# A change to a kernel

A Trainium2 kernel in raw Bass. Each change is traced through the code before it is run; then its result is given, and at the end why.

## The inputs

The reference program's inputs, by name, type and shape:

~~~text
x: float32 [8, 512, 256]
ctx_1024: float32 [8, 64, 256]
mask_BxS2_bf1: bool [8, 64]
mask_Bx1x1xS2_ff1: float32 [8, 1, 1, 64]
mask_SxS2_ik1: int32 [512, 64]
g_xattn: float32 [4]
g_ffn: float32 [4]
L0_xattn_Wq: float32 [256, 256]
L0_xattn_bq: float32 [256]
L0_xattn_Wkv: float32 [256, 512]
L0_xattn_bkv: float32 [512]
L0_xattn_Wo: float32 [256, 256]
L0_xattn_bo: float32 [256]
L0_ffn_gamma_light: float32 [256]
L0_ffn_wq_light: float32 [256, 512]
L0_ffn_wkv_light: float32 [256, 1024]
L0_ffn_wo_light: float32 [512, 256]
L0_ffn_q_routing_token: float32 [256]
L0_ffn_kv_routing_token: float32 [256]
L0_ffn_gamma_heavy: float32 [256]
L0_ffn_wq_heavy: float32 [256, 512]
L0_ffn_wkv_heavy: float32 [1024, 256]
L0_ffn_wo_heavy: float32 [512, 256]
L1_xattn_Wq: float32 [256, 256]
L1_xattn_bq: float32 [256]
L1_xattn_Wk: float32 [256, 256]
L1_xattn_bk: float32 [256]
L1_xattn_Wv: float32 [256, 256]
L1_xattn_bv: float32 [256]
L1_xattn_Wo: float32 [256, 256]
L1_xattn_bo: float32 [256]
L1_ffn_ln_gamma: float32 [256]
L1_ffn_ln_beta: float32 [256]
L1_ffn_fc1_q: int32 [256, 1024]
L1_ffn_fc1_scales: float32 [2, 1024]
L1_ffn_fc1_bias: float32 [1024]
L1_ffn_fc2_q: int32 [1024, 256]
L1_ffn_fc2_scales: float32 [8, 256]
L1_ffn_fc2_bias: float32 [256]
L2_xattn_Wq: float32 [256, 256]
L2_xattn_bq: float32 [256]
L2_xattn_Wk: float32 [256, 256]
L2_xattn_bk: float32 [256]
L2_xattn_Wv: float32 [256, 256]
L2_xattn_bv: float32 [256]
L2_ffn_wf: float32 [256, 256]
L2_ffn_uf: float32 [256, 256]
L2_ffn_bf: float32 [256]
L2_ffn_wi: float32 [256, 256]
L2_ffn_ui: float32 [256, 256]
L2_ffn_bi: float32 [256]
L2_ffn_wc: float32 [256, 256]
L2_ffn_uc: float32 [256, 256]
L2_ffn_bc: float32 [256]
L2_ffn_wo: float32 [256, 256]
L2_ffn_uo: float32 [256, 256]
L2_ffn_bo: float32 [256]
L2_ffn_in_c: float32 [256]
L3_xattn_w_q: float32 [256, 256]
L3_xattn_b_q: float32 [256]
L3_xattn_w_k: float32 [256, 256]
L3_xattn_b_k: float32 [256]
L3_xattn_w_v: float32 [256, 256]
L3_xattn_b_v: float32 [256]
L3_xattn_w_o: float32 [256, 256]
L3_xattn_b_o: float32 [256]
L3_ffn_gate_w: float32 [8, 256]
L3_ffn_rms_w: float32 [256]
L3_ffn_W1: float32 [8, 704, 256]
L3_ffn_W2: float32 [8, 704, 256]
L3_ffn_W3: float32 [8, 256, 704]
~~~

## The kernel

This version passes the check below. Parts that the changes do not touch are left out, as marked.

~~~python
from contextlib import ExitStack
from math import exp
import concourse.bass as bass
from concourse import mybir
import numpy as np
F32 = mybir.dt.float32
BF16 = mybir.dt.bfloat16
I32 = mybir.dt.int32
U8 = mybir.dt.uint8
ALU = mybir.AluOpType
ACT = mybir.ActivationFunctionType
AX_X = mybir.AxisListType.X
P = 128
B, S, D = 8, 512, 256
TB = S // P
NT = B * TB
KD = D // P
# ... lines 18 to 116 left out
def flamingo_kernel(nc, T, out, stages):
    ctx = ExitStack()
    with ctx:
# ... lines 120 to 149 left out
        xnT = sb("xnT", [P, KD, S])
# ... lines 151 to 155 left out
        PS = ctx.enter_context(nc.psum_tensor("PS", [P, 8, 512], F32))
# ... lines 157 to 259 left out
        def act_copy_xnT(act, s, i, banks=(0, 1), dst=xnT):
# ... lines 261 to 264 left out
        env.LN_MARKS, env.PS, env.act_copy_xnT, env.const = LN_MARKS, PS, act_copy_xnT, const
# ... lines 266 to 269 left out
        env.x_updated, env.xn, env.xnT, env.zeros_ready = x_updated, xn, xnT, zeros_ready
# ... lines 271 to 418 left out
    s.sems = {n: sem(f"{s.name}_{n}") for n in (
        "k_psum", "k_ready", "v_psum", "v_ready", "keys", "zeroed", "setup", "q_psum", "q_ready", "swap_psum", "swap_read", "q_roped",
        "scores", "max_ready", "maxT_psum", "maxT_ready", "shifted_psum", "exp_ready", "pv_psum",
        "den_psum", "recip_ready", "o_ready", "y_psum", "biased")}
# ... lines 423 to 449 left out
def xattn_pe(pe, e, s):
    PS, nc = e.PS, e.nc
# ... lines 452 to 478 left out
    def query(b, f):
        pe.wait_ge(s.xnT_ready, KD * (b + 1))
        for k in range(KD):
            last = nc.tensor.matmul(PS[:, BANK_M + f, :], s.wq[:, k, f * P:(f + 1) * P], e.xnT[:, k, :],
# ... lines 483 to 579 left out
        nc.tensor.matmul(out, e.const("before"), m.picked[:, TB * NE:(2 * TB + 1) * NE], start=True, stop=False)
# ... lines 581 to 591 left out
        now, before, old, route, place = turn_of(s, n)
# ... lines 593 to 692 left out
    u.sems = {n: sem(f"{s.name}_unit_{n}") for n in ("summed", "mean", "squared", "scaled", "ready", "product", "dot", "dots")}
# ... lines 694 to 724 left out
def xattn_act(act, order, e, s):
    PS, nc = e.PS, e.nc
# ... lines 727 to 733 left out
    def copy_xnT(b, k):
        act.wait_ge(s.xnT_psum, KD * b + k + 1)
        wait_for(act, s.sems["q_psum"], KD * b)
        nc.scalar.activation(e.xnT[:, k, :], PS[:, BANK_M + k, :], ACT.Copy).then_inc(s.xnT_ready, 1)
# ... lines 738 to 828 left out
        now, before, old, route, place = turn_of(s, n)
# ... lines 830 to 878 left out
    PS = e.PS
# ... lines 880 to 1075 left out
        now, before, old, route, place = turn_of(s, n)
# ... lines 1077 to 1261 left out
        now, before, old, route, place = turn_of(s, n)
# ... lines 1263 to 1305 left out
    s.sems = {n: sem(f"{s.name}_{n}") for n in (
        "setup", "var2_ready", "rstd2_ready", "hn_ready", "up_psum", "y_ready", "down_psum", "residual", "added")}
# ... lines 1308 to 1312 left out
    PS, nc = e.PS, e.nc
# ... lines 1314 to 1367 left out
    PS, nc = e.PS, e.nc
# ... lines 1369 to 1436 left out
    PS = e.PS
# ... lines 1438 to 1524 left out
    s.sems = {n: sem(f"{s.name}_{n}") for n in (
        "k_psum", "k_ready", "qk_psum", "qk_ready", "v_psum", "v_ready", "scores", "shifted_ready",
        "exp_ready", "pT_psum", "pT_ready", "out_psum")}
# ... lines 1528 to 1578 left out
def xattn2_out(pe, e, s, j, bank=0):
# ... lines 1580 to 1663 left out
def xattn2_add(dve, e, s, j, bank=0):
# ... lines 1665 to 1669 left out
def xattn2_last_pe(pe, e, s):
    f, j = s.next, B - 1
    pe.wait_ge(f.weights_loaded, 16 * len(f.loads))
    pe.wait_ge(f.xnT_ready, KD)
    ffn2_gate_of_rows(pe, e, f, 0)
    pe.wait_ge(s.previous.sems["added"], NT)
    ffn2_gate_of_rows(pe, e, f, 2)
    xattn2_turn_rows(pe, e, s, j)
    pe.wait_ge(f.sems["c_ready"], 1)
    ffn2_gate_of_state(pe, e, f, 0)
    xattn2_scores(pe, e, s, j)
    ffn2_gate_of_state(pe, e, f, 2)
    ffn2_own(pe, e, f, 0)
    ffn2_own(pe, e, f, 1)
    xattn2_turn_probs(pe, e, s, j)
    ffn2_own(pe, e, f, 2)
    xattn2_out(pe, e, s, j, bank=4)
    ffn2_own(pe, e, f, 3)
    pe.wait_ge(e.x_updated, f.x_before)
    ffn2_gate_of_rows(pe, e, f, 1)
    pe.wait_ge(f.sems["own_ready"], TB)
    e.pe_transpose_xn(pe, f, 1)
    ffn2_gate_of_state(pe, e, f, 1)
def xattn2_last_act(act, order, e, s):
    f, j = s.next, B - 1
    xattn2_copy_rows(act, e, s, j)
    act.wait_ge(f.weights_loaded, 16 * len(f.loads))
    xattn2_exponentials(act, e, s, j)
    xattn2_copy_probs(act, e, s, j)
    for n, g in enumerate((0, 2, 1)):
        if g == 1:
            e.act_copy_xnT(act, f, 1)
        for m in range(KD):
            act.wait_ge(f.sems["gate_psum"], KD * n + m + 1)
            ffn2_gate(e, f, g, m)
def xattn2_last_dve(dve, order, e, s):
    f, j = s.next, B - 1
    dve.wait_ge(f.weights_loaded, 16 * len(f.loads))
    xattn2_norm(dve, order, e, s, j)
    dve.tensor_copy(f.cT, f.c0.rearrange("p (k o) -> p k o", o=1).broadcast_to([P, KD, S])).then_inc(f.sems["c_ready"], 1)
    xattn2_rows(dve, e, s, j)
    ffn2_variance(dve, order, e, f, 1)
    xattn2_shift(dve, order, e, s, j)
    e.ln_apply(dve, f, 1)
    xattn2_sums(dve, order, e, s, j)
    ffn2_own_rows(dve, e, f, 0, 0)
    ffn2_own_rows(dve, e, f, 0, 1)
    xattn2_add(dve, e, s, j, bank=4)
    ffn2_own_rows(dve, e, f, 0, 2)
    ffn2_own_rows(dve, e, f, 0, 3)
    ffn2_state(dve, order, e, f, 0)
def xattn2_last_pool(pool, order, e, s):
    xattn2_power(pool, e, s, B - 1)
    e.pool_rstd(pool, s.next, 1)
GATES = ("f", "i", "c")
def plan_ffn2(s, T, sem, small):
    s.w.at = s.w.at + 2 * KD * FF
    take = s.w.take
    s.wx = [take(KD, D) for _ in GATES]
    s.wc = [take(KD, D) for _ in GATES]
    s.wo, s.uo = take(KD, D), take(KD, D)
    s.w.at = s.previous.previous.w.at
    s.bg = take(3, KD)
    s.bo, s.c0 = take(D), take(KD)
    for g, n in enumerate(GATES):
        s.loads.append((s.wx[g], T[f"L2_ffn_w{n}"].rearrange("p (k n) -> p k n", k=KD)))
        s.loads.append((s.wc[g], T[f"L2_ffn_u{n}"].rearrange("p (k n) -> p k n", k=KD)))
        s.loads.append((s.bg[:, g, :], T[f"L2_ffn_b{n}"]))
    s.loads += [(s.wo, T["L2_ffn_wo"].rearrange("p (k n) -> p k n", k=KD)),
                (s.uo, T["L2_ffn_uo"].rearrange("p (k n) -> p k n", k=KD)),
                (s.bo, T["L2_ffn_bo"].broadcast_to([P, D])), (s.c0, T["L2_ffn_in_c"])]
    take = s.a.take
    s.cT = take(KD, S)
    s.gates = take(3, KD, S)
    s.a.at = s.a.end - (NT + TB) * D
    s.own = take(NT, D)
    s.last = take(TB, D)
    s.var_ready, s.rstd_ready, s.ln_ready, s.xnT_psum, s.xnT_ready = (
        s.own_sem(f"{s.name}_own_{n}") for n in ("var_ready", "rstd_ready", "ln_ready", "xnT_psum", "xnT_ready"))
    s.sems = {n: s.own_sem(f"{s.name}_{n}") for n in (
        "gate_psum", "gate_ready", "c_ready", "own_psum", "own_ready", "last_psum", "last_ready", "sum_ready", "pool_sum", "tanh_ready")}
# ... lines 1751 to 1761 stand in the diff
            last = e.nc.tensor.matmul(e.PS[:, 2 + KD * g + m, :], s.wc[g][:, k, m * P:(m + 1) * P], s.cT[:, k, :],
                                      start=False, stop=k == KD - 1)
        last.then_inc(s.sems["gate_psum"], 1)
def ffn2_own(pe, e, s, t):
    for k in range(KD):
        last = e.nc.tensor.matmul(e.PS[:, t // 2, (t % 2) * D:(t % 2 + 1) * D], e.xnT[:, k, t * P:(t + 1) * P],
                                  s.wo[:, k, :], start=k == 0, stop=k == KD - 1)
    last.then_inc(s.sems["own_psum"], 1)
def ffn2_pe(pe, e, s):
    PS, nc = e.PS, e.nc
# ... lines 1772 to 1780 stand in the diff
        for g in range(3):
            ffn2_gate_of_state(pe, e, s, g)
            if g == 1:
                pe.wait_ge(s.sems["own_ready"], TB * (i + 1))
                e.pe_transpose_xn(pe, s, i + 1)
    pe.wait_ge(s.sems["c_ready"], B + 1)
    for t in range(TB):
        for k in range(KD):
            last = nc.tensor.matmul(PS[:, 2 + t // 2, (t % 2) * D:(t % 2 + 1) * D], s.cT[:, k, t * P:(t + 1) * P],
                                    s.uo[:, k, :], start=k == 0, stop=k == KD - 1)
    last.then_inc(s.sems["last_psum"], 1)
def ffn2_gate(e, s, g, m):
    e.nc.scalar.activation(s.gates[:, g, m, :], e.PS[:, 2 + KD * g + m, :], ACT.Tanh if g == 2 else ACT.Sigmoid,
                           bias=s.bg[:, g, m:m + 1]).then_inc(s.sems["gate_ready"], 1)
def ffn2_act(act, order, e, s):
    NG = 3 * KD
    with act.Fori(1, B) as i:
        act.wait_ge(s.sems["c_ready"], i + 1)
        for g in range(3):
            for m in range(KD):
                act.wait_ge(s.sems["gate_psum"], NG * i + KD * g + m + 1)
                ffn2_gate(e, s, g, m)
            if g == 1:
                e.act_copy_xnT(act, s, i + 1)
SUMS_ON_DVE = 2
def tail_tanh(act, e, f, b):
    if b < SUMS_ON_DVE:
        act.wait_ge(f.sems["sum_ready"], b + 1)
    else:
        act.wait_ge(f.sems["pool_sum"], b - SUMS_ON_DVE + 1)
    own = f.own[:, b * TB:(b + 1) * TB, :]
    e.nc.scalar.activation(own, own, ACT.Tanh).then_inc(f.sems["tanh_ready"], 1)
def tail_sum(dve, e, f, b):
    own = f.own[:, b * TB:(b + 1) * TB, :]
    if b == 0:
        last = e.PS[:, 2:4, :].rearrange("p b (t d) -> p (b t) d", d=D)
        dve.wait_ge(f.sems["own_ready"], NT)
        dve.wait_ge(f.sems["last_psum"], 1)
        dve.tensor_tensor(own, last, own, ALU.add).then_inc(f.sems["sum_ready"], 1)
        dve.tensor_copy(f.last, last).then_inc(f.sems["last_ready"], 1)
    else:
        dve.wait_ge(f.sems["last_ready"], 1)
        dve.tensor_tensor(own, own, f.last, ALU.add).then_inc(f.sems["sum_ready"], 1)
def tail_sum_on_pool(pool, e, f, b):
    pool.wait_ge(f.sems["own_ready"], NT)
    pool.wait_ge(f.sems["last_ready"], 1)
    own = f.own[:, b * TB:(b + 1) * TB, :]
    e.nc.gpsimd.tensor_tensor(own, own, f.last, ALU.add).then_inc(f.sems["pool_sum"], 1)
def tail_add(dve, e, f, b):
    dve.wait_ge(f.sems["tanh_ready"], b + 1)
    tiles = e.x_all[:, b * TB:(b + 1) * TB, :]
    dve.scalar_tensor_tensor(tiles, f.own[:, b * TB:(b + 1) * TB, :], f.gate, tiles, ALU.mult, ALU.add).then_inc(e.x_updated, TB)
def ffn2_variance(dve, order, e, s, i):
    for t in range(TB):
        e.ln_stats(dve, order, i, t)
    e.ln_variance(dve, order, s)
def ffn2_own_rows(dve, e, s, i, t):
    dve.wait_ge(s.sems["own_psum"], TB * i + 2 * (t // 2) + 2)
    dve.tensor_tensor(s.own[:, i * TB + t, :], e.PS[:, t // 2, (t % 2) * D:(t % 2 + 1) * D], s.bo, ALU.add)\
        .then_inc(s.sems["own_ready"], 1)
def ffn2_state(dve, order, e, s, i):
    NG = 3 * KD
    dve.wait_ge(s.sems["gate_ready"], NG * i + 2 * KD)
    dve.wait_ge(s.sems["c_ready"], i + 1)
    dve.wait_ge(s.sems["gate_psum"], NG * (i + 1))
    order.mark(dve.tensor_tensor(s.cT, s.cT, s.gates[:, 0, :, :], ALU.mult))
    dve.wait_ge(s.sems["gate_ready"], NG * (i + 1))
    order.mark(dve.tensor_tensor(s.gates[:, 1, :, :], s.gates[:, 1, :, :], s.gates[:, 2, :, :], ALU.mult))
    order.settle()
    dve.tensor_tensor(s.cT, s.cT, s.gates[:, 1, :, :], ALU.add).then_inc(s.sems["c_ready"], 1)
def ffn2_dve(dve, order, e, s):
    with dve.Fori(1, B) as i:
        order.turn(i, e.LN_MARKS + 2, first=1)
        for t in range(TB):
            ffn2_own_rows(dve, e, s, i, t)
        e.dve_layernorm(dve, order, s, i + 1)
        ffn2_state(dve, order, e, s, i)
    order.end(B)
def ffn2_pool(pool, order, e, s):
    with pool.Fori(1, B) as i:
# ... lines 1861 to 1890 left out
    m.sems = {n: sem(f"{s.name}_{n}") for n in (
        "norm_var", "norm_rstd", "norm_ready", "y_ready", "residual", "yT_psum", "yT_ready", "lr_psum", "lr_ready",
        "xn_shift", "diff_ready", "ratio_ready", "share_ready", "picked", "ranks_psum", "ranks_ready", "slots", "meta_ready")}
# ... lines 1894 to 1924 left out
    s.sems = {n: sem(f"{s.name}_{n}") for n in (
        "tiles_ready", "rowT_psum", "rowT_ready", "up_psum", "gate_psum", "silu_ready", "meta_part", "meta_ready",
        "h_ready", "hT_psum", "hT_ready", "y_psum", "y_copied")}
# ... lines 1928 to 1932 left out
def moe_buffers(e, s):
# ... lines 1934 to 1939 left out
    m.result = e.xnT[:, :, :].rearrange("p k n -> p (k n)").rearrange("p (b d) -> p b d", d=D)
# ... lines 1941 to 1968 left out
    PS, nc = e.PS, e.nc
# ... lines 1970 to 2024 left out
    PS, nc = e.PS, e.nc
# ... lines 2026 to 2072 left out
    PS = e.PS
# ... lines 2074 to 2182 left out
    s.earlier = s.a.take(TB, S)
# ... lines 2184 to 2198 left out
    s.sems = {n: sem(f"{s.name}_{n}") for n in (
        "setup", "sumsq_ready", "rnorm_ready", "unit_ready", "dots_ready", "cd_psum",
        "shifted", "cd_exp", "cd_final", "cd_log", "cd_u", "score_row", "score_psum", "score_ready", "score_stored",
        "scores_spread", "slots_ready",
        "forth_loaded0", "forth_loaded1", "zero_rows", "results_stored", "light_x", "merged")}
# ... lines 2204 to 2212 left out
        p.heavy, p.sems = heavy, {n: sem(f"{s.name}_{part}_{n}") for n in names}
# ... lines 2214 to 2310 left out
def colt_pe(pe, e, s):
    PS, nc = e.PS, e.nc
# ... lines 2313 to 2325 left out
    def keys(p, j):
# ... lines 2327 to 2336 left out
        for k in range(KD):
            last = nc.tensor.matmul(PS[:, BANK[p.heavy, "k", j], :], s.wk[p.heavy][:, k, m * P:(m + 1) * P], e.xnT[:, k, :],
                                    start=k == 0, stop=k == KD - 1)
        last.then_inc(p.sems["k_psum"], 1)
    def values_of_tokens(p, j):
# ... lines 2342 to 2346 left out
        for t in range(TB):
            for k in range(KD):
                last = nc.tensor.matmul(PS[:, BANK[p.heavy, "v", j], t * P:(t + 1) * P], e.xnT[:, k, t * P:(t + 1) * P],
# ... lines 2350 to 2359 left out
    def queries(p, j):
# ... lines 2361 to 2366 left out
        x, wide = (s.hxT, NQ) if p.heavy else (e.xnT, S)
# ... lines 2368 to 2498 left out
def colt_act(act, order, e, s):
    PS, nc = e.PS, e.nc
# ... lines 2501 to 2503 left out
    def copy_xT(p, i):
        for k in range(KD):
            act.wait_ge(p.sems["xT_psum"], KD * (i - 1 if p.heavy else i) + k + 1)
            nc.scalar.activation(e.xnT[:, k, :], PS[:, BANK[p.heavy, "x", KD * i + k], :], ACT.Copy).then_inc(p.sems["xT_ready"], 1)
# ... lines 2508 to 2609 left out
    PS = e.PS
# ... lines 2611 to 2908 left out
~~~

## The check

Each version is built for the chip and then run in the instruction-level simulator with its race detector on. The run must end, and the outputs must be finite and agree with the reference within bounds. A version can fail by a data race, a semaphore race, a deadlock, NaN or inf, wrong values, a read of memory that it has not written, or a refusal by the build. The simulator fills memory that was never written with NaN and refuses most reads of bytes that still belong to an earlier tile.

## Change 1, to the kernel above

~~~diff
--- before.py
+++ after.py
@@ -1751,11 +1751,13 @@
     s.looks_ahead = True
     s.entered = s.previous
     s.pe, s.act, s.dve, s.pool = ffn2_pe, ffn2_act, ffn2_dve, ffn2_pool
+def ffn2_part_of_rows(pe, e, s, g, m):
+    for k in range(KD):
+        e.nc.tensor.matmul(e.PS[:, 2 + KD * g + m, :], s.wx[g][:, k, m * P:(m + 1) * P], e.xnT[:, k, :],
+                           start=k == 0, stop=False)
 def ffn2_gate_of_rows(pe, e, s, g):
     for m in range(KD):
-        for k in range(KD):
-            e.nc.tensor.matmul(e.PS[:, 2 + KD * g + m, :], s.wx[g][:, k, m * P:(m + 1) * P], e.xnT[:, k, :],
-                               start=k == 0, stop=False)
+        ffn2_part_of_rows(pe, e, s, g, m)
 def ffn2_gate_of_state(pe, e, s, g):
     for m in range(KD):
         for k in range(KD):
@@ -1772,9 +1774,10 @@
     NG = 3 * KD
     with pe.Fori(1, B) as i:
         pe.wait_ge(s.xnT_ready, KD * (i + 1))
-        pe.wait_ge(s.sems["gate_ready"], NG * i)
         for g in range(3):
-            ffn2_gate_of_rows(pe, e, s, g)
+            for m in range(KD):
+                pe.wait_ge(s.sems["gate_ready"], NG * (i - 1) + KD * g + m + 1)
+                ffn2_part_of_rows(pe, e, s, g, m)
         for t in range(TB):
             ffn2_own(pe, e, s, t)
         pe.wait_ge(s.sems["c_ready"], i + 1)
~~~

### Trace

1. The diff, hunk by hunk.
- Hunk 1 adds `ffn2_part_of_rows(pe, e, s, g, m)`: the KD matmuls of one PSUM bank `2 + KD * g + m`, reading `s.wx[g]` and `e.xnT`. `ffn2_gate_of_rows` now calls it for each m.
- Hunk 2, in `ffn2_pe`: drops `pe.wait_ge(s.sems["gate_ready"], NG * i)` before the g loop.
- Hunk 2 also adds, before each bank's pair of matmuls, `pe.wait_ge(s.sems["gate_ready"], NG * (i - 1) + KD * g + m + 1)`. It touches banks 2 to 7 and the semaphore `gate_ready`.

2. Constants: D = 256 and P = 128 give KD = 2; NG = 3 * KD = 6; B = 8; TB = 4. Banks by gate: g=0 uses 2 and 3, g=1 uses 4 and 5, g=2 uses 6 and 7. Each output is S = 512 columns, one full bank, within the one-bank rule. Bank 7 is the last of `[P, 8, 512]`, so no index leaves PSUM.

3. Does the helper alter the matmul group? For k=0 `start=True`, for k=1 `start=False`, `stop=False`; then `ffn2_gate_of_state` continues with `start=False` and stops at k=1. Order, operands and flags are those of the old nested loop. In the prologue, `xattn2_last_pe` still calls `ffn2_gate_of_rows` with the same effect. The name is defined at module level and `pe`, `e`, `s` are passed. Closed by `start=k == 0, stop=False`.

4. What does the new wait assume? For trip i, bank (g, m) may be rewritten once ACT has read that bank for row i-1. The threshold counts ACT reads as if trip i-1 had read in the order g = 0, 1, 2. The increments come from `ffn2_gate`: `.then_inc(s.sems["gate_ready"], 1)`, on ACT alone.

5. A middle trip, i = 4. Trip 3 of `ffn2_act` runs `for g in range(3): for m in range(KD)`, so its reads raise `gate_ready` to 19 (bank 2), 20 (3), 21 (4), 22 (5), 23 (6), 24 (7). PE at i = 4 waits 18 + 1 = 19 for bank 2, 20 for bank 3, up to 24 for bank 7. Each threshold matches its own bank. The last trip, i = 7: waits 37 to 42, the six reads of trip 6. These close: the count order and bank order agree.

6. The first trip, i = 1. The previous reads are not those of `ffn2_act`, because its loop begins at 1; row 0 is handled in `xattn2_last_act`: `for n, g in enumerate((0, 2, 1)):`. The reads of row 0 therefore raise `gate_ready` thus: 1 = bank 2, 2 = bank 3, 3 = bank 6, 4 = bank 7, 5 = bank 4, 6 = bank 5. Its waits `KD * n + m + 1` use n, the position, which agrees with PE's prologue order of state parts: 0, 2, then 1.

7. PE waits at i = 1: bank 2 at 1 and bank 3 at 2, right. Bank 4 at 0 + 2 + 0 + 1 = 3 and bank 5 at 4. Value 3 means ACT has read bank 6, and 4 means bank 7. Neither says anything of banks 4 and 5. Bank 6 at 5 and bank 7 at 6 are later than needed, so safe. Suspicion: may PE write bank 4 with `start=True` while the gate g = 1 of row 0 is still to be read there?

8. Does another wait cover it? The loop begins with `pe.wait_ge(s.xnT_ready, KD * (i + 1))`, 4 at i = 1. The copies for it come from ACT: `if g == 1: e.act_copy_xnT(act, f, 1)`, which stands before the two `ffn2_gate` calls of g = 1. The body of that copy is left out, but a copy issued ahead of these reads cannot signal their completion. So `xnT_ready` at 4 leaves banks 4 and 5 unread.

9. Does PE's own earlier work help? The prologue ends with `ffn2_gate_of_state(pe, e, f, 1)`, which writes banks 4 and 5 and raises `gate_psum` to 5 and 6. It is followed on the PE queue by the loop's waits on 4 of `xnT_ready`, 1 and 2 of `gate_ready`, and 3. By the order of ACT's instructions, 3 and 4 are reached before its copy of xnT. None of these waits depends on the reads numbered 5 and 6. ACT's read of bank 4 needs only `gate_psum` at 5, and is then released at the same time as PE goes on.

10. The interval: after the state matmuls of bank 4, PE has two matmuls for bank 5, four for banks 2 and 3, and then writes bank 4. ACT meanwhile has the bank 4 read of 512 columns, then bank 5. Timing may put the reads first in part, but no semaphore does. A write to bank 4 by TensorE against a ScalarE read of the same bank and quadrants is unordered. The Trainium skill's PSUM page says that two engines on one bank and quadrant at once raise a collision and that the hardware does not arbitrate; it asks for semaphores by bank. Bank 5, with threshold 4, has the same fault against the read numbered 6.

11. Did the removed wait carry anything else? At i = 1 the old value was 6, after both g = 1 reads, so it alone covered this order. The own-product matmuls into banks 0 and 1 follow the g loop, whose last wait is NG * (i - 1) + 6 = NG * i, so what follows is covered as before. The earlier matmuls read `xnT`, already awaited, and `wx`, loaded before the prologue through `f.weights_loaded`.

12. Can the new waits hang? At i = 1 value 6 needs ACT's reads 5 and 6, which need `gate_psum` 5 and 6 from matmuls issued before the loop. For later trips the six reads need trip i-1's state matmuls, already issued, and `c_ready`, which DVE raises from earlier counts. No cycle appears. A semaphore race? One engine increments `gate_ready`, in a strict FIFO as the Trainium skill gives for ScalarE, and it is not cleared in the printed lines. The count is unambiguous; it merely stands for the wrong banks.

13. Weighing: the steady trips are sound, the build has no new kind of operand, and no hang follows. The fault met first is in the first trip: the row-0 gates are read in order 0, 2, 1 while the new thresholds assume 0, 1, 2. PE's overwrite of banks 4 and 5 is unordered with ACT's reads on every schedule, though stale or lost values depend on timing. The race detector is forecast to report a data race on PSUM bank 4 between PE and ACT.

Verdict before the run: it fails with a data race (chance of passing: 4 in 100).

### Result

The version failed with a data race.

~~~text
PsumBankConflict: PSUM bank conflict (core 0): Activation READ(PS) and the earlier PE WRITE(PS) both use PSUM bank 4, partitions 0-31, and nothing orders them: the earlier instruction is PE instruction #5362 and engine Activation is only synchronized with PE instructions through #5354.
Prior Instruction I-18944 :  PE Matmult out=[dt.float32@PS_set+2048:[[4096, 128], [1, 512]]] in=[dt.float32@xnT_set+512:[[1024, 128], [1, 512]], dt.float32@mem_set+14080:[[35532, 128], [1, 128]]] start_tensor_calc=False stop_tensor_calc=False tile_size=(128, 128) tile_position=(0, 0) 
Current Instruction I-3856 : ACT Activation wait:S[L2_ffn_gate_psum]>=5 out=[dt.float32@mem_set+20480:[[35532, 128], [1, 512]]] in=[dt.float32@PS_set+2048:[[4096, 128], [1, 512]], dt.float32@mem_set+17678:[[35532, 128], [1, 1]], 1, 0] func=ActivationFunctionType.Sigmoid  update:S[L2_ffn_gate_ready]++1
~~~

## Trying a fix

Steps 6 and 7 found it: the ACT Sigmoid waiting on `L2_ffn_gate_psum` >= 5 is row 0's bank 4 read, and PE #5362 overwrites that bank after a threshold of 3. One wait for NG before the loop covers row 0's order and keeps every per-bank wait.

~~~diff
--- before.py
+++ after.py
@@ -1773,4 +1773,5 @@
     PS, nc = e.PS, e.nc
     NG = 3 * KD
+    pe.wait_ge(s.sems["gate_ready"], NG)
     with pe.Fori(1, B) as i:
         pe.wait_ge(s.xnT_ready, KD * (i + 1))
~~~

At count 6 ACT has read all six banks of row 0, so trip 1 may write them in any order. From trip 2 on, ACT's order 0, 1, 2 agrees with the thresholds. The six reads need only matmuls issued before the new wait, so a deadlock is unlikely. The remaining risk is a second hazard in the steady trips that the early failure hid; the printed waits on `xnT_ready`, `own_ready` and `c_ready` speak against one. Chance of passing: 92 in 100.

The patched version passed the check.

The run confirms that the wait for `NG` before the loop orders row 0's reads before PE's rewrites; bank 5 was not tested alone, and the patched version was not run on a chip. The patch cures the fault. It gives up the per-bank overlap in the first trip and keeps it in the later ones. The forecast's "need only matmuls" omits `e.act_copy_xnT(act, f, 1)`, which ACT issues ahead of the last two reads. The body of that copy is left out, but the run shows that its waits do not block the new wait. The forecast's "PE #5362 overwrites that bank" is also inexact: with `xnT_set+512` and `start_tensor_calc=False`, #5362 is the k=1 matmul, which adds to what the k=0 matmul before it overwrote.

## Why change 1 failed

The deciding rule is the check's: accesses of two engines to one PSUM bank in the same 32-partition quadrant must be ordered. The Trainium skill's PSUM page gives that rule for the chip. Before the change, `pe.wait_ge(s.sems["gate_ready"], NG * i)` ordered these lines, because a full count holds whatever the order of the reads.

A chip is exposed too: the page reports collisions with wrong data, and an early write would destroy unread gates. Whether the two accesses overlap in time on a chip was not tried.

The trace in hindsight. The forecast was right. Steps 6 and 7 decided it, and step 10's count of matmuls holds: with the two row matmuls of bank 4 it gives the distance from #5354 to #5362.

Step 8 touched a left-out copy body, but its argument needs only that the copy stands ahead of the two reads. The result settles bank 4. The fault at bank 5, named in step 10, was not reported separately, and the patched version's wait for `NG` before the loop removes it.

To carry over. When one wait on a full count is split into waits per bank, list which read each count stands for in every piece of code that increments it, including a first trip issued elsewhere in another order.
